# A change to a kernel

A Trainium2 kernel in Tile for eight cores. Each change is traced through the code before it is run; then its result is given, and at the end why.

## The inputs

From the reference program:

~~~python
kernel_name = 'mk_flamingo_gated_d1_seqx_r8_f01f62'
~~~

The reference program's inputs, by name, type and shape, before any split over the cores:

~~~text
x: bfloat16 [4, 256, 256]
fside_BxS2xS2_0: bfloat16 [4, 256, 256]
ctx_1024: bfloat16 [4, 256, 128]
g_xattn: bfloat16 [1]
g_ffn: bfloat16 [1]
L0_ffn_expert_wealth: bfloat16 [8]
L0_ffn_conf_W: bfloat16 [8, 256]
L0_ffn_conf_b: bfloat16 [8]
L0_ffn_base_gate: bfloat16 [256, 896]
L0_ffn_base_up: bfloat16 [256, 896]
L0_ffn_base_down: bfloat16 [896, 256]
L0_ffn_gate_A: bfloat16 [8, 256, 64]
L0_ffn_gate_B: bfloat16 [8, 64, 896]
L0_ffn_up_A: bfloat16 [8, 256, 64]
L0_ffn_up_B: bfloat16 [8, 64, 896]
L0_ffn_down_A: bfloat16 [8, 896, 64]
L0_ffn_down_B: bfloat16 [8, 64, 256]
~~~

## The kernel

This version passes the check below.

~~~python
import concourse.bass as bass
import concourse.tile as tile
from concourse import mybir
F32 = mybir.dt.float32
BF16 = mybir.dt.bfloat16
U32 = mybir.dt.uint32
ALU = mybir.AluOpType
ACTF = mybir.ActivationFunctionType
AX = mybir.AxisListType
EPS = 1e-6
LN_EPS = 1e-5
QMAX = 127.0
MAGIC = 12582912.0
SCALING = 0.25
NG = 3
GROUP = [list(range(8))]
def input_shard_spec():
    pair = ("core_a", "core_b")
    return {
        "x": (pair, None, None),
        "fside_BxS2xS2_0": (pair, None, None),
        "ctx_1024": (pair, None, None),
    }
def kernel(tc, ins, outs):
    nc = tc.nc
    with tc.tile_pool(name="sb", bufs=1) as sb, tc.tile_pool(
        name="ps", bufs=1, space=bass.MemoryType.PSUM
    ) as ps:
        every = sb.tile([128, 8, 256], BF16, name="every")
        mine = sb.tile([128, 256], BF16, name="mine")
        idf = sb.tile([128, 128], F32, name="idf")
        nc.gpsimd.memset(idf[:], 1.0)
        nc.gpsimd.affine_select(idf[:], idf[:], [[1, 128]], ALU.is_equal, 0.0, base=0, channel_multiplier=-1)
        with tc.collective(replica_groups=GROUP, shared_outs=[every[:]], sems=1) as cc:
            with tc.manual_schedule():
                body(tc, nc, ins, sb, ps, idf, mine)
            (recv,) = cc.sems
            inc = cc.remote_dma_broadcast_einops(every[:], mine[:], remote_sem=recv, repeat="R p f -> S p R f")
            cc.wait_inc(recv, inc, acquire=[every[:]])
        nc.sync.dma_start(out=outs[0][:].rearrange("b (h p) d -> p (b h) d", p=128), in_=every[:])
def body(tc, nc, ins, sb, ps, idf, mine):
    V, S, G, T, D = nc.vector, nc.scalar, nc.gpsimd, nc.tensor, nc.sync
    x = ins["x"][0]
    n = [0]
    def t(shape, dt=F32, name=None):
        n[0] += 1
        nm = name or f"t{n[0]}"
        return sb.tile(shape, dt, name=nm, tag=nm)
    nb = [0]
    def bank(shape, dt=F32, tag=None):
        n[0] += 1
        nb[0] += 1
        tag = tag or "b"
        return ps.tile(shape, dt, name=f"p{n[0]}", tag=tag, bufs=NG if tag == "g" else 8 - NG)
    xt = t([128, 2, 256], BF16, "xt")
    D.dma_start(out=xt[:], in_=x.rearrange("(j p) d -> p j d", p=128))
    wt = t([128, 2, 256], BF16, "wt")
    S.dma_start(out=wt[:], in_=ins["fside_BxS2xS2_0"][0].rearrange("(j p) d -> p j d", p=128))
    dwt = t([128, 2, 128], BF16, "dwt")
    S.dma_start(out=dwt[:], in_=ins["ctx_1024"][0].rearrange("(j p) d -> p j d", p=128))
    S.preload_act_table(ACTF.Silu)
    def load(name, shape, src):
        o = t(shape, BF16, name)
        D.dma_start(out=o[:], in_=src)
        return o
    cw = load("cw", [8, 256], ins["L0_ffn_conf_W"][:, :])
    gg = t([128, 2], BF16, "gg")
    D.dma_start(out=gg[:, 0:1], in_=ins["g_xattn"][:].partition_broadcast(128))
    D.dma_start(out=gg[:, 1:2], in_=ins["g_ffn"][:].partition_broadcast(128))
    bg = load("bg", [128, 2, 896], ins["L0_ffn_base_gate"][:].rearrange("(p k) i -> p k i", k=2))
    cb = load("cb", [128, 8], ins["L0_ffn_conf_b"][:].partition_broadcast(128))
    wea = load("wea", [128, 8], ins["L0_ffn_expert_wealth"][:].partition_broadcast(128))
    ga = t([128, 2, 8, 64], BF16, "ga")
    ua = t([128, 2, 8, 64], BF16, "ua")
    for o, nm in ((ga, "L0_ffn_gate_A"), (ua, "L0_ffn_up_A")):
        for k in range(2):
            D.dma_start(out=o[:, k], in_=ins[nm][:].rearrange("e (p k) r -> k p e r", k=2)[k])
    half = D.partition_id() % 2
    xo = load("xo", [128, 256], x[bass.ds(half * 128, 128), :])
    bu = load("bu", [128, 2, 896], ins["L0_ffn_base_up"][:].rearrange("(p k) i -> p k i", k=2))
    gb = load("gb", [128, 4, 896], ins["L0_ffn_gate_B"][:].flatten().rearrange("(j p i) -> p j i", p=128, i=896))
    ub = load("ub", [128, 4, 896], ins["L0_ffn_up_B"][:].flatten().rearrange("(j p i) -> p j i", p=128, i=896))
    da = t([128, 7, 8, 64], BF16, "da")
    for c in range(7):
        D.dma_start(out=da[:, c], in_=ins["L0_ffn_down_A"][:].rearrange("e (p c) r -> c p e r", c=7)[c])
    bd = load("bd", [128, 7, 256], ins["L0_ffn_base_down"][:].rearrange("(p c) h -> p c h", c=7))
    db = load("db", [128, 4, 256], ins["L0_ffn_down_B"][:].flatten().rearrange("(j p h) -> p j h", p=128, h=256))
    wu = t([128, 512], BF16, "wu")
    V.memset(wu[:], 1.0)
    vhalf = V.partition_id() % 2
    nhalf = t([128, 2], F32, "nhalf")
    V.memset(nhalf[:], -0.5)
    ones = t([128, 128], F32, "ones")
    V.memset(ones[:], 1.0)
    magic = t([128, 1], F32, "magic")
    V.memset(magic[:], MAGIC)
    ecol = t([128, 4], F32, "ecol")
    G.iota(ecol[0:64, :], [[2, 4]], base=0, channel_multiplier=0, allow_small_or_imprecise_dtypes=True)
    G.iota(ecol[64:128, :], [[2, 4]], base=1, channel_multiplier=0, allow_small_or_imprecise_dtypes=True)
    idb = t([128, 128], BF16, "idb")
    V.tensor_copy(idb[:], idf[:])
    primed = []
    def prime():
        g = bank([128, 2, 2, 128], tag="g")
        primed.append(g)
        T.matmul(g[:].rearrange("p a b c -> p (a b c)"), lhsT=wu[:, 0:128], rhs=wu[:], start=True, stop=True)
    def warm(k):
        for _ in range(k):
            T.matmul(primed[0][:, 0, 0], lhsT=wu[:, 0:128], rhs=wu[:, 0:128], start=False, stop=True, skip_group_check=True)
    def tr(o, i):
        T.transpose(o, i, (idf if i.dtype == F32 else idb)[: i.shape[0], : i.shape[0]])
    def row(o, col):
        T.transpose(o, col.broadcast_to([128, 128]), idf[:])
    def pow_nhalf(o, i):
        G.tensor_tensor(o, i, nhalf[:, 0 : i.shape[1]], ALU.pow)
    def absmax(o, i):
        V.tensor_reduce(o, i, AX.X, ALU.max, apply_absolute_value=True)
    def ln_stats(src, nt):
        st, mv, ve, rstd = t([128, nt, 6]), t([128, nt, 2]), t([128, nt]), t([128, nt])
        for j in range(nt):
            V.bn_stats(st[:, j, :], src[:, j, :])
        for j in range(nt):
            V.bn_aggr(mv[:, j, :], st[:, j, :])
        V.tensor_scalar(ve[:], mv[:, :, 1], LN_EPS, None, ALU.add)
        pow_nhalf(rstd[:], ve[:])
        return mv, rstd
    def scales(amax):
        k = amax.shape[1]
        sc, rc = t([128, k]), t([128, k])
        V.tensor_scalar(sc[:], amax, EPS, 1.0 / QMAX, ALU.max, ALU.mult)
        V.reciprocal(rc[:], sc[:])
        return sc, rc
    for _ in range(NG):
        prime()
    mv1, rstd1 = ln_stats(xt, 2)
    wTp = bank([128, 2, 256], BF16)
    warm(7)
    for c in range(2):
        for j in range(2):
            tr(wTp[:, c, j * 128 : (j + 1) * 128], wt[:, j, c * 128 : (c + 1) * 128])
    dTp = bank([128, 256], BF16)
    warm(3)
    for j in range(2):
        tr(dTp[:, j * 128 : (j + 1) * 128], dwt[:, j, :])
    cwp = bank([128, 2, 8], BF16)
    for k in range(2):
        T.transpose(cwp[:, k, :], cw[:, k::2], idb[:8, :8])
    aw1 = t([128, 2])
    absmax(aw1[:], wTp[:])
    wT1 = t([128, 2, 256], BF16)
    S.activation(wT1[:], wTp[:], ACTF.Copy)
    xn = t([128, 2, 256])
    for j in range(2):
        V.tensor_scalar(xn[:, j, :], xt[:, j, :], mv1[:, j, 0:1], rstd1[:, j : j + 1], ALU.subtract, ALU.mult)
    xTp = [bank([128, 256]) for _ in range(2)]
    warm(8)
    for j in range(2):
        for c in range(2):
            tr(xTp[c][:, j * 128 : (j + 1) * 128], xn[:, j, c * 128 : (c + 1) * 128])
    def recip_floor(aw, kc):
        raw, L = t([128, kc]), t([128, kc])
        V.tensor_scalar(aw[:], aw[:], EPS, None, ALU.max)
        V.reciprocal(raw[:], aw[:])
        V.tensor_scalar(L[:], raw[:], EPS, 1e-12, ALU.mult, ALU.max)
        return raw, L
    raw1, L1 = recip_floor(aw1, 2)
    ax1, r1, inv1, s1 = t([128, 2]), t([128, 2]), t([128, 2]), t([128, 2])
    for c in range(2):
        cs = slice(c, c + 1)
        absmax(ax1[:, cs], xTp[c][:])
        V.scalar_tensor_tensor(r1[:, cs], ax1[:, cs], raw1[:, cs], L1[:, cs], ALU.mult, ALU.max)
        pow_nhalf(inv1[:, cs], r1[:, cs])
    aw2 = t([128, 1])
    absmax(aw2[:], dTp[:])
    wT2 = t([128, 256], BF16)
    S.activation(wT2[:], dTp[:], ACTF.Copy)
    tg = t([128, 2])
    S.activation(tg[:], gg[:], ACTF.Tanh)
    raw2, L2 = recip_floor(aw2, 1)
    xsT = t([128, 2, 256])
    wsT = t([128, 2, 256])
    V.tensor_tensor(s1[:, 0:1], r1[:, 0:1], inv1[:, 0:1], ALU.mult)
    S.activation(xsT[:, 0, :], xTp[0][:], ACTF.Copy, scale=inv1[:, 0:1])
    V.tensor_scalar(wsT[:, 0, :], wT1[:, 0, :], s1[:, 0:1], None, ALU.mult)
    V.tensor_tensor(s1[:, 1:2], r1[:, 1:2], inv1[:, 1:2], ALU.mult)
    S.activation(xsT[:, 1, :], xTp[1][:], ACTF.Copy, scale=inv1[:, 1:2])
    V.tensor_scalar(wsT[:, 1, :], wT1[:, 1, :], s1[:, 1:2], None, ALU.mult)
    wb = bank([128, 2, 256])
    warm(26)
    xb = bank([128, 2, 256])
    for c in range(2):
        for dst, src in ((wb, wsT), (xb, xsT)):
            for j in range(2):
                tr(dst[:, j, c * 128 : (c + 1) * 128], src[:, c, j * 128 : (j + 1) * 128])
    amw, amx = t([128, 2]), t([128, 2])
    absmax(amw[:], wb[:])
    absmax(amx[:, 0:1], xb[:, 0, :])
    wsc, rw1 = t([128, 2]), t([128, 2])
    V.tensor_scalar(wsc[:], amw[:], EPS, 1.0 / QMAX, ALU.max, ALU.mult)
    absmax(amx[:, 1:2], xb[:, 1, :])
    V.reciprocal(rw1[:], wsc[:])
    xsc, rx1 = scales(amx[:])
    wqf = t([128, 2, 256])
    for j in range(2):
        S.activation(wqf[:, j, :], wb[:, j, :], ACTF.Identity, scale=rw1[:, j : j + 1], bias=magic[:])
    rxb = bank([128, 256])
    warm(18)
    for j in range(2):
        row(rxb[:, j * 128 : (j + 1) * 128], rx1[:, j : j + 1])
    qf = t([128, 2, 256])
    for c in range(2):
        V.tensor_tensor(qf[:, c, :], xsT[:, c, :], rxb[:], ALU.mult)
    wqp = bank([128, 2, 256])
    for j in range(2):
        for c in range(2):
            tr(wqp[:, c, j * 128 : (j + 1) * 128], wqf[:, j, c * 128 : (c + 1) * 128])
    xq = t([128, 2, 256], BF16)
    V.tensor_scalar(xq[:], qf[:], MAGIC, MAGIC, ALU.add, ALU.subtract)
    V.tensor_scalar(xq[:], xq[:], QMAX, -QMAX, ALU.min, ALU.max)
    wq = t([128, 2, 256], BF16)
    V.tensor_scalar(wq[:], wqp[:], MAGIC, QMAX, ALU.subtract, ALU.min)
    V.tensor_scalar(wq[:], wq[:], -QMAX, None, ALU.max)
    xsp = bank([128, 256])
    for j in range(2):
        row(xsp[:, j * 128 : (j + 1) * 128], xsc[:, j : j + 1])
    xsb = t([128, 256])
    S.activation(xsb[:], xsp[:], ACTF.Copy)
    hp = [bank([128, 256]) for _ in range(2)]
    warm(17)
    for m in range(2):
        for c in range(2):
            T.matmul(hp[m][:], lhsT=wq[:, c, m * 128 : (m + 1) * 128], rhs=xq[:, c, :], start=(c == 0), stop=(c == 1))
    gs, us = t([128, 256]), t([128, 256])
    sg = t([128, 256])
    V.scalar_tensor_tensor(gs[:], hp[0][:], wsc[:, 0:1], xsb[:], ALU.mult, ALU.mult)
    S.activation(sg[:], gs[:], ACTF.Silu)
    V.scalar_tensor_tensor(us[:], hp[1][:], wsc[:, 1:2], xsb[:], ALU.mult, ALU.mult)
    a = t([128, 256])
    V.tensor_tensor(a[:], sg[:], us[:], ALU.mult)
    ax2, r2, inv2, s2 = t([128, 1]), t([128, 1]), t([128, 1]), t([128, 1])
    absmax(ax2[:], a[:])
    V.scalar_tensor_tensor(r2[:], ax2[:], raw2[:], L2[:], ALU.mult, ALU.max)
    pow_nhalf(inv2[:], r2[:])
    cwT = t([128, 2, 8], F32, "cwT")
    V.tensor_copy(cwT[:], cwp[:])
    hwea = t([128, 8])
    V.tensor_scalar(hwea[:], wea[:], 0.5, None, ALU.mult)
    htg = t([128, 1])
    V.tensor_scalar(htg[:], tg[:, 1:2], 0.5, None, ALU.mult)
    csp = bank([128, 8])
    warm(26)
    for k in range(2):
        T.matmul(csp[:], lhsT=ones[:], rhs=cwT[:, k, :], start=(k == 0), stop=(k == 1))
    csum = t([128, 8])
    S.activation(csum[:], csp[:], ACTF.Copy)
    asT = t([128, 128])
    V.tensor_scalar(asT[:], a[:, bass.ds(vhalf * 128, 128)], inv2[:], None, ALU.mult)
    V.tensor_tensor(s2[:], r2[:], inv2[:], ALU.mult)
    dsT = t([128, 256])
    V.tensor_scalar(dsT[:], wT2[:], s2[:], None, ALU.mult)
    ab = bank([128, 128])
    warm(3)
    tr(ab[:], asT[:])
    dbk = bank([128, 2, 128])
    warm(2)
    for j in range(2):
        tr(dbk[:, j, :], dsT[:, j * 128 : (j + 1) * 128])
    ama, amd = t([128, 1]), t([128, 2])
    absmax(ama[:], ab[:])
    absmax(amd[:], dbk[:])
    asc, ra = t([128, 1]), t([128, 1])
    dsc, rd = t([128, 2]), t([128, 2])
    V.tensor_scalar(asc[:], ama[:], EPS, 1.0 / QMAX, ALU.max, ALU.mult)
    V.tensor_scalar(dsc[:], amd[:], EPS, 1.0 / QMAX, ALU.max, ALU.mult)
    V.reciprocal(rd[:], dsc[:])
    V.reciprocal(ra[:], asc[:])
    dqf = t([128, 2, 128])
    for j in range(2):
        S.activation(dqf[:, j, :], dbk[:, j, :], ACTF.Identity, scale=rd[:, j : j + 1], bias=magic[:])
    rab = bank([128, 128])
    warm(10)
    row(rab[:], ra[:])
    aqf = t([128, 128])
    V.tensor_tensor(aqf[:], asT[:], rab[:], ALU.mult)
    aq = t([128, 128], BF16)
    V.tensor_scalar(aq[:], aqf[:], MAGIC, MAGIC, ALU.add, ALU.subtract)
    V.tensor_scalar(aq[:], aq[:], QMAX, -QMAX, ALU.min, ALU.max)
    dqp = bank([128, 256])
    for j in range(2):
        tr(dqp[:, j * 128 : (j + 1) * 128], dqf[:, j, :])
    dq = t([128, 256], BF16)
    V.tensor_scalar(dq[:], dqp[:], MAGIC, QMAX, ALU.subtract, ALU.min)
    V.tensor_scalar(dq[:], dq[:], -QMAX, None, ALU.max)
    dsp = bank([128, 256])
    for j in range(2):
        row(dsp[:, j * 128 : (j + 1) * 128], dsc[:, j : j + 1])
    dsb = t([128, 256])
    S.activation(dsb[:], dsp[:], ACTF.Copy)
    cs2 = t([128, 1])
    V.tensor_tensor(cs2[:], asc[:], tg[:, 0:1], ALU.mult)
    op = bank([128, 256])
    warm(4)
    T.matmul(op[:], lhsT=aq[:], rhs=dq[:], start=True, stop=True)
    x1 = t([128, 1, 256])
    V.scalar_tensor_tensor(x1[:, 0, :], op[:], cs2[:], dsb[:], ALU.mult, ALU.mult)
    V.tensor_tensor(x1[:, 0, :], x1[:, 0, :], xo[:], ALU.add)
    warm(11)
    mv2, rstd2 = ln_stats(x1, 1)
    x1p = bank([128, 2, 128], tag="b")
    for k in range(2):
        tr(x1p[:, k, :], x1[:, 0, k::2])
    warm(8)
    x1T = t([128, 2, 128])
    S.activation(x1T[:], x1p[:], ACTF.Copy)
    cp = bank([128, 8], tag="b")
    for k in range(2):
        T.matmul(cp[:], lhsT=x1T[:, k, :], rhs=cwT[:, k, :], start=(k == 0), stop=(k == 1))
    xn2 = t([128, 256], BF16)
    V.tensor_scalar(xn2[:], x1[:, 0, :], mv2[:, 0, 0:1], rstd2[:], ALU.subtract, ALU.mult)
    x2p = bank([128, 2, 128], BF16, tag="b")
    warm(2)
    for k in range(2):
        tr(x2p[:, k, :], xn2[:, k::2])
    x2T = t([128, 2, 128], BF16)
    S.activation(x2T[:], x2p[:], ACTF.Copy)
    zb = t([128, 8])
    V.scalar_tensor_tensor(zb[:], csum[:], mv2[:, 0, 0:1], cp[:], ALU.mult, ALU.subtract, reverse1=True)
    V.scalar_tensor_tensor(zb[:], zb[:], rstd2[:], cb[:], ALU.mult, ALU.add)
    th = t([128, 8])
    S.activation(th[:], zb[:], ACTF.Tanh, scale=0.5)
    bids = t([128, 8])
    V.scalar_tensor_tensor(bids[:], th[:], 1.0, hwea[:], ALU.add, ALU.mult)
    m8, i8, idx = t([128, 8]), t([128, 8], U32), t([128, 2])
    V.max(m8[:], bids[:])
    V.max_index(i8[:], m8[:], bids[:])
    df, rw = t([128, 2]), t([128, 2])
    V.tensor_tensor(df[:, 0:1], m8[:, 0:1], m8[:, 1:2], ALU.subtract)
    V.tensor_tensor(df[:, 1:2], m8[:, 1:2], m8[:, 0:1], ALU.subtract)
    V.tensor_copy(idx[:], i8[:, 0:2])
    S.activation(rw[:], df[:], ACTF.Tanh, scale=0.5)
    V.tensor_scalar(rw[:], rw[:], 1.0, htg[:], ALU.add, ALU.mult)
    zT = []
    def zproj(A):
        zp = bank([128, 4, 128], tag="b")
        for j in range(4):
            for k in range(2):
                T.matmul(zp[:, j, :], lhsT=A[:, k, 2 * j : 2 * j + 2, :].rearrange("p e r -> p (e r)"), rhs=x2T[:, k, :], start=(j == 0 and k == 0), stop=(j == 3 and k == 1), skip_group_check=True)
        z = t([128, 4, 128], BF16)
        S.activation(z[:], zp[:], ACTF.Copy)
        zT.append(z)
    warm(4)
    zproj(ga)
    warm(3)
    ixp = bank([128, 256], tag="b")
    for s in range(2):
        row(ixp[:, s * 128 : (s + 1) * 128], idx[:, s : s + 1])
    ixr = t([128, 256], BF16)
    S.activation(ixr[:], ixp[:], ACTF.Copy)
    zproj(ua)
    mb = t([128, 4, 2, 128], BF16)
    for j in range(4):
        V.tensor_scalar(mb[:, j].rearrange("p s k -> p (s k)"), ixr[:], ecol[:, j : j + 1], SCALING, ALU.is_equal, ALU.mult)
    zm = [t([128, 4, 2, 128], BF16) for _ in range(2)]
    for m in range(2):
        V.tensor_tensor(zm[m][:], mb[:], zT[m][:].unsqueeze(2).broadcast_to([128, 4, 2, 128]), ALU.mult)
    wp = bank([128, 256], tag="b")
    for s in range(2):
        row(wp[:, s * 128 : (s + 1) * 128], rw[:, s : s + 1])
    wB = t([128, 2, 128], BF16)
    S.activation(wB[:], wp[:].rearrange("p (s k) -> p s k", s=2), ACTF.Copy)
    st = []
    for c in range(7):
        if c % 2 == 0:
            sb_ = bank([128, 2, 2, 128], tag="b")
        st.append(sb_[:, c % 2])
        for m, B in enumerate((bg, bu)):
            for k in range(2):
                T.matmul(sb_[:, c % 2, m], lhsT=B[:, k, c::7], rhs=x2T[:, k, :], start=(c % 2 == 0 and m == 0 and k == 0), stop=((c % 2 == 1 or c == 6) and m == 1 and k == 1), skip_group_check=True)
    gu, hw, hsum = [], [], []
    def seed(c):
        g = primed[c] if c < NG else bank([128, 2, 2, 128], tag="g")
        gu.append(g)
        S.activation(g[:], st[c].unsqueeze(2).broadcast_to([128, 2, 2, 128]), ACTF.Copy)
    def lora(c):
        for m, B in enumerate((gb, ub)):
            for j in range(4):
                T.matmul(gu[c][:, m], lhsT=B[:, j, c::7], rhs=zm[m][:, j], start=False, stop=(m == 1 and j == 3), skip_group_check=True)
        sl, slw, h = (t([128, 2, 128], BF16) for _ in range(3))
        S.activation(sl[:], gu[c][:, 0], ACTF.Silu)
        V.tensor_tensor(slw[:], sl[:], wB[:], ALU.mult)
        V.tensor_tensor(h[:], slw[:], gu[c][:, 1], ALU.mult)
        hs = t([128, 128], BF16)
        V.tensor_tensor(hs[:], h[:, 0, :], h[:, 1, :], ALU.add)
        hw.append(h)
        hsum.append(hs)
    def down(c, q):
        for j in (2 * q, 2 * q + 1):
            T.matmul(tp[q][:, j % 2, :], lhsT=da[:, c, 2 * j : 2 * j + 2, :].rearrange("p e r -> p (e r)"), rhs=hw[c][:], start=(c == 0 and j % 2 == 0), stop=(c == 6 and j % 2 == 1), skip_group_check=True)
    def base(c):
        T.matmul(yp[:], lhsT=hsum[c][:], rhs=bd[:, c, :], start=(c == 0), stop=False, skip_group_check=True)
    tm = t([128, 4, 256], BF16)
    def tmask(j):
        V.tensor_tensor(tm[:, j, :], tp[j // 2][:, j % 2, :], mb[:, j].rearrange("p s k -> p (s k)"), ALU.mult)
    for c in range(NG):
        seed(c)
    for c in range(4):
        lora(c)
        seed(c + NG)
    yp = bank([128, 256], tag="b")
    tp = [bank([128, 2, 256], tag="b") for _ in range(2)]
    for c in range(4):
        down(c, 0)
        down(c, 1)
        base(c)
        if c < 3:
            lora(c + 4)
            if c + 4 + NG < 7:
                seed(c + 4 + NG)
    down(4, 0)
    down(4, 1)
    down(5, 0)
    down(6, 0)
    tmask(0)
    tmask(1)
    down(5, 1)
    down(6, 1)
    tmask(2)
    tmask(3)
    base(4)
    base(5)
    base(6)
    for j in range(4):
        for s in range(2):
            T.matmul(yp[:], lhsT=tm[:, j, s * 128 : (s + 1) * 128], rhs=db[:, j, :], start=False, stop=(j == 3 and s == 1), skip_group_check=True)
    V.tensor_tensor(mine[:], yp[:], x1[:, 0, :], ALU.add)
~~~

## The check

Each version is built for the chip and then run in the instruction-level simulator with its race detector on. The run must end, and the outputs must be finite and agree with the reference within bounds. A version can fail by a data race, a semaphore race, a deadlock, NaN or inf, wrong values, a read of memory that it has not written, or a refusal by the build. The simulator fills memory that was never written with NaN and refuses most reads of bytes that still belong to an earlier tile. Tile gives a tile its slot at its first write; tiles of one tag take their slots in the order in which the code first writes them, while other ready work may be reordered; a deadlock over slots is found when the kernel is built.

## Change 1, to the kernel above

~~~diff
--- before.py
+++ after.py
@@ -1,6 +1,6 @@
 import concourse.bass as bass
 import concourse.tile as tile
-from concourse import mybir
+from concourse import dve_ops, mybir
 F32 = mybir.dt.float32
 BF16 = mybir.dt.bfloat16
 U32 = mybir.dt.uint32
@@ -88,12 +88,8 @@
     wu = t([128, 512], BF16, "wu")
     V.memset(wu[:], 1.0)
     vhalf = V.partition_id() % 2
-    nhalf = t([128, 2], F32, "nhalf")
-    V.memset(nhalf[:], -0.5)
     ones = t([128, 128], F32, "ones")
     V.memset(ones[:], 1.0)
-    magic = t([128, 1], F32, "magic")
-    V.memset(magic[:], MAGIC)
     ecol = t([128, 4], F32, "ecol")
     G.iota(ecol[0:64, :], [[2, 4]], base=0, channel_multiplier=0, allow_small_or_imprecise_dtypes=True)
     G.iota(ecol[64:128, :], [[2, 4]], base=1, channel_multiplier=0, allow_small_or_imprecise_dtypes=True)
@@ -111,25 +107,16 @@
         T.transpose(o, i, (idf if i.dtype == F32 else idb)[: i.shape[0], : i.shape[0]])
     def row(o, col):
         T.transpose(o, col.broadcast_to([128, 128]), idf[:])
-    def pow_nhalf(o, i):
-        G.tensor_tensor(o, i, nhalf[:, 0 : i.shape[1]], ALU.pow)
     def absmax(o, i):
         V.tensor_reduce(o, i, AX.X, ALU.max, apply_absolute_value=True)
     def ln_stats(src, nt):
-        st, mv, ve, rstd = t([128, nt, 6]), t([128, nt, 2]), t([128, nt]), t([128, nt])
+        st, mv, rstd = t([128, nt, 6]), t([128, nt, 2]), t([128, nt])
         for j in range(nt):
             V.bn_stats(st[:, j, :], src[:, j, :])
         for j in range(nt):
             V.bn_aggr(mv[:, j, :], st[:, j, :])
-        V.tensor_scalar(ve[:], mv[:, :, 1], LN_EPS, None, ALU.add)
-        pow_nhalf(rstd[:], ve[:])
+            G.tensor_scalar(rstd[:, j : j + 1], mv[:, j, 1:2], LN_EPS, -0.5, ALU.add, ALU.pow)
         return mv, rstd
-    def scales(amax):
-        k = amax.shape[1]
-        sc, rc = t([128, k]), t([128, k])
-        V.tensor_scalar(sc[:], amax, EPS, 1.0 / QMAX, ALU.max, ALU.mult)
-        V.reciprocal(rc[:], sc[:])
-        return sc, rc
     for _ in range(NG):
         prime()
     mv1, rstd1 = ln_stats(xt, 2)
@@ -145,102 +132,108 @@
     cwp = bank([128, 2, 8], BF16)
     for k in range(2):
         T.transpose(cwp[:, k, :], cw[:, k::2], idb[:8, :8])
-    aw1 = t([128, 2])
+    wa = t([128, 2, 256], BF16)
+    S.activation(wa[:], wt[:], ACTF.Abs)
+    da_ = t([128, 2, 128], BF16)
+    S.activation(da_[:], dwt[:], ACTF.Abs)
+    aw1, aw2 = t([128, 2]), t([128, 1])
     absmax(aw1[:], wTp[:])
-    wT1 = t([128, 2, 256], BF16)
-    S.activation(wT1[:], wTp[:], ACTF.Copy)
-    xn = t([128, 2, 256])
+    xn, xna = t([128, 2, 256]), t([128, 2, 256])
+    xTp = [bank([128, 257]) for _ in range(2)]
+    warm(8)
     for j in range(2):
         V.tensor_scalar(xn[:, j, :], xt[:, j, :], mv1[:, j, 0:1], rstd1[:, j : j + 1], ALU.subtract, ALU.mult)
-    xTp = [bank([128, 256]) for _ in range(2)]
-    warm(8)
-    for j in range(2):
         for c in range(2):
             tr(xTp[c][:, j * 128 : (j + 1) * 128], xn[:, j, c * 128 : (c + 1) * 128])
     def recip_floor(aw, kc):
-        raw, L = t([128, kc]), t([128, kc])
-        V.tensor_scalar(aw[:], aw[:], EPS, None, ALU.max)
-        V.reciprocal(raw[:], aw[:])
-        V.tensor_scalar(L[:], raw[:], EPS, 1e-12, ALU.mult, ALU.max)
-        return raw, L
-    raw1, L1 = recip_floor(aw1, 2)
-    ax1, r1, inv1, s1 = t([128, 2]), t([128, 2]), t([128, 2]), t([128, 2])
+        raw = t([128, kc])
+        V.tensor_scalar(raw[:], aw[:], EPS, None, ALU.max)
+        V.reciprocal(raw[:], raw[:])
+        return raw
+    def floor_into(o, aw):
+        V.tensor_scalar(o, aw, 1e-12, EPS, ALU.mult, ALU.max)
+    for c in range(2):
+        floor_into(xTp[c][:, 256:257], aw1[:, c : c + 1])
+    raw1 = recip_floor(aw1, 2)
+    S.activation(xna[:, 0, :], xn[:, 0, :], ACTF.Abs)
+    wT1 = t([128, 2, 256], BF16)
+    S.activation(wT1[:], wTp[:], ACTF.Copy)
+    S.activation(xna[:, 1, :], xn[:, 1, :], ACTF.Abs)
+    ax1, inv1, s1 = t([128, 2]), t([128, 2]), t([128, 2])
     for c in range(2):
         cs = slice(c, c + 1)
         absmax(ax1[:, cs], xTp[c][:])
-        V.scalar_tensor_tensor(r1[:, cs], ax1[:, cs], raw1[:, cs], L1[:, cs], ALU.mult, ALU.max)
-        pow_nhalf(inv1[:, cs], r1[:, cs])
-    aw2 = t([128, 1])
+        G.tensor_scalar(inv1[:, cs], ax1[:, cs], raw1[:, cs], -0.5, ALU.mult, ALU.pow)
     absmax(aw2[:], dTp[:])
+    raw2 = recip_floor(aw2, 1)
+    a = t([128, 257])
+    floor_into(a[:, 256:257], aw2[:])
     wT2 = t([128, 256], BF16)
     S.activation(wT2[:], dTp[:], ACTF.Copy)
     tg = t([128, 2])
     S.activation(tg[:], gg[:], ACTF.Tanh)
-    raw2, L2 = recip_floor(aw2, 1)
-    xsT = t([128, 2, 256])
-    wsT = t([128, 2, 256])
-    V.tensor_tensor(s1[:, 0:1], r1[:, 0:1], inv1[:, 0:1], ALU.mult)
-    S.activation(xsT[:, 0, :], xTp[0][:], ACTF.Copy, scale=inv1[:, 0:1])
-    V.tensor_scalar(wsT[:, 0, :], wT1[:, 0, :], s1[:, 0:1], None, ALU.mult)
-    V.tensor_tensor(s1[:, 1:2], r1[:, 1:2], inv1[:, 1:2], ALU.mult)
-    S.activation(xsT[:, 1, :], xTp[1][:], ACTF.Copy, scale=inv1[:, 1:2])
-    V.tensor_scalar(wsT[:, 1, :], wT1[:, 1, :], s1[:, 1:2], None, ALU.mult)
-    wb = bank([128, 2, 256])
-    warm(26)
-    xb = bank([128, 2, 256])
-    for c in range(2):
-        for dst, src in ((wb, wsT), (xb, xsT)):
-            for j in range(2):
-                tr(dst[:, j, c * 128 : (c + 1) * 128], src[:, c, j * 128 : (j + 1) * 128])
-    amw, amx = t([128, 2]), t([128, 2])
-    absmax(amw[:], wb[:])
-    absmax(amx[:, 0:1], xb[:, 0, :])
-    wsc, rw1 = t([128, 2]), t([128, 2])
-    V.tensor_scalar(wsc[:], amw[:], EPS, 1.0 / QMAX, ALU.max, ALU.mult)
-    absmax(amx[:, 1:2], xb[:, 1, :])
+    def smooth(o, ax, raw, inv):
+        V.scalar_tensor_tensor(o, ax, raw, inv, ALU.mult, ALU.mult)
+    xsT, wsT = t([128, 2, 256]), t([128, 2, 256])
+    invb, sbk = bank([128, 256]), bank([128, 256])
+    warm(20)
+    for c in range(2):
+        cs = slice(c, c + 1)
+        row(invb[:, c * 128 : (c + 1) * 128], inv1[:, cs])
+        smooth(s1[:, cs], ax1[:, cs], raw1[:, cs], inv1[:, cs])
+        S.activation(xsT[:, c, :], xTp[c][:, 0:256], ACTF.Copy, scale=inv1[:, cs])
+        row(sbk[:, c * 128 : (c + 1) * 128], s1[:, cs])
+        S.activation(wsT[:, c, :], wT1[:, c, :], ACTF.Copy, scale=s1[:, cs])
+    junk = t([128, 256])
+    def row_scale(o, mag, rows):
+        V.tensor_tensor_reduce(junk[:, 0 : mag.shape[-1]], mag, rows, 1.0 / QMAX, EPS / QMAX, ALU.mult, ALU.max, o)
+    def quant(o, v, rows):
+        V.custom_op(dve_ops.TENSOR_MUL_SAT, out=o, in0=v, in1=rows, s0=QMAX, s1=-QMAX)
+    def rnd(o, v):
+        V.tensor_scalar(o, v, MAGIC, MAGIC, ALU.add, ALU.subtract)
+    xsc, rx1, wsc, rw1 = t([128, 2]), t([128, 2]), t([128, 2]), t([128, 2])
+    for j in range(2):
+        row_scale(xsc[:, j : j + 1], xna[:, j, :], invb[:])
+    row_scale(wsc[:, 0:1], wa[:, 0, :], sbk[:])
+    V.reciprocal(rx1[:], xsc[:])
+    row_scale(wsc[:, 1:2], wa[:, 1, :], sbk[:])
     V.reciprocal(rw1[:], wsc[:])
-    xsc, rx1 = scales(amx[:])
-    wqf = t([128, 2, 256])
-    for j in range(2):
-        S.activation(wqf[:, j, :], wb[:, j, :], ACTF.Identity, scale=rw1[:, j : j + 1], bias=magic[:])
-    rxb = bank([128, 256])
-    warm(18)
-    for j in range(2):
-        row(rxb[:, j * 128 : (j + 1) * 128], rx1[:, j : j + 1])
-    qf = t([128, 2, 256])
-    for c in range(2):
-        V.tensor_tensor(qf[:, c, :], xsT[:, c, :], rxb[:], ALU.mult)
-    wqp = bank([128, 2, 256])
-    for j in range(2):
-        for c in range(2):
-            tr(wqp[:, c, j * 128 : (j + 1) * 128], wqf[:, j, c * 128 : (c + 1) * 128])
-    xq = t([128, 2, 256], BF16)
-    V.tensor_scalar(xq[:], qf[:], MAGIC, MAGIC, ALU.add, ALU.subtract)
-    V.tensor_scalar(xq[:], xq[:], QMAX, -QMAX, ALU.min, ALU.max)
-    wq = t([128, 2, 256], BF16)
-    V.tensor_scalar(wq[:], wqp[:], MAGIC, QMAX, ALU.subtract, ALU.min)
-    V.tensor_scalar(wq[:], wq[:], -QMAX, None, ALU.max)
-    xsp = bank([128, 256])
-    for j in range(2):
-        row(xsp[:, j * 128 : (j + 1) * 128], xsc[:, j : j + 1])
+    rxb, rwb, xsp = bank([128, 256]), bank([128, 256]), bank([128, 256])
+    warm(10)
+    for b, col in ((rxb, rx1), (rwb, rw1), (xsp, xsc)):
+        for j in range(2):
+            row(b[:, j * 128 : (j + 1) * 128], col[:, j : j + 1])
     xsb = t([128, 256])
     S.activation(xsb[:], xsp[:], ACTF.Copy)
+    qx, qw = t([128, 2, 256]), t([128, 2, 256])
+    xq, wq = t([128, 2, 256], BF16), t([128, 2, 256], BF16)
+    for c in range(2):
+        quant(qx[:, c, :], xsT[:, c, :], rxb[:])
+    for c in range(2):
+        rnd(xq[:, c, :], qx[:, c, :])
+    for c in range(2):
+        quant(qw[:, c, :], wsT[:, c, :], rwb[:])
+    for c in range(2):
+        rnd(wq[:, c, :], qw[:, c, :])
     hp = [bank([128, 256]) for _ in range(2)]
-    warm(17)
+    warm(12)
     for m in range(2):
         for c in range(2):
             T.matmul(hp[m][:], lhsT=wq[:, c, m * 128 : (m + 1) * 128], rhs=xq[:, c, :], start=(c == 0), stop=(c == 1))
-    gs, us = t([128, 256]), t([128, 256])
-    sg = t([128, 256])
+    gs, us, sg = t([128, 256]), t([128, 256]), t([128, 256])
     V.scalar_tensor_tensor(gs[:], hp[0][:], wsc[:, 0:1], xsb[:], ALU.mult, ALU.mult)
     S.activation(sg[:], gs[:], ACTF.Silu)
     V.scalar_tensor_tensor(us[:], hp[1][:], wsc[:, 1:2], xsb[:], ALU.mult, ALU.mult)
-    a = t([128, 256])
-    V.tensor_tensor(a[:], sg[:], us[:], ALU.mult)
-    ax2, r2, inv2, s2 = t([128, 1]), t([128, 1]), t([128, 1]), t([128, 1])
+    for k, off in ((0, vhalf * 128), (1, 128 - vhalf * 128)):
+        V.tensor_tensor(a[:, k * 128 : (k + 1) * 128], sg[:, bass.ds(off, 128)], us[:, bass.ds(off, 128)], ALU.mult)
+    ax2, inv2, s2 = t([128, 1]), t([128, 1]), t([128, 1])
     absmax(ax2[:], a[:])
-    V.scalar_tensor_tensor(r2[:], ax2[:], raw2[:], L2[:], ALU.mult, ALU.max)
-    pow_nhalf(inv2[:], r2[:])
+    G.tensor_scalar(inv2[:], ax2[:], raw2[:], -0.5, ALU.mult, ALU.pow)
+    aTp = bank([128, 128])
+    warm(12)
+    tr(aTp[:], a[:, 0:128])
+    aTa = t([128, 128])
+    S.activation(aTa[:], aTp[:], ACTF.Abs)
     cwT = t([128, 2, 8], F32, "cwT")
     V.tensor_copy(cwT[:], cwp[:])
     hwea = t([128, 8])
@@ -248,58 +241,42 @@
     htg = t([128, 1])
     V.tensor_scalar(htg[:], tg[:, 1:2], 0.5, None, ALU.mult)
     csp = bank([128, 8])
-    warm(26)
     for k in range(2):
         T.matmul(csp[:], lhsT=ones[:], rhs=cwT[:, k, :], start=(k == 0), stop=(k == 1))
     csum = t([128, 8])
     S.activation(csum[:], csp[:], ACTF.Copy)
-    asT = t([128, 128])
-    V.tensor_scalar(asT[:], a[:, bass.ds(vhalf * 128, 128)], inv2[:], None, ALU.mult)
-    V.tensor_tensor(s2[:], r2[:], inv2[:], ALU.mult)
-    dsT = t([128, 256])
-    V.tensor_scalar(dsT[:], wT2[:], s2[:], None, ALU.mult)
-    ab = bank([128, 128])
-    warm(3)
-    tr(ab[:], asT[:])
-    dbk = bank([128, 2, 128])
-    warm(2)
-    for j in range(2):
-        tr(dbk[:, j, :], dsT[:, j * 128 : (j + 1) * 128])
-    ama, amd = t([128, 1]), t([128, 2])
-    absmax(ama[:], ab[:])
-    absmax(amd[:], dbk[:])
-    asc, ra = t([128, 1]), t([128, 1])
-    dsc, rd = t([128, 2]), t([128, 2])
-    V.tensor_scalar(asc[:], ama[:], EPS, 1.0 / QMAX, ALU.max, ALU.mult)
-    V.tensor_scalar(dsc[:], amd[:], EPS, 1.0 / QMAX, ALU.max, ALU.mult)
+    asT, dsT = t([128, 128]), t([128, 256])
+    smooth(s2[:], ax2[:], raw2[:], inv2[:])
+    inv2b, s2b = bank([128, 128]), bank([128, 128])
+    warm(4)
+    row(inv2b[:], inv2[:])
+    row(s2b[:], s2[:])
+    S.activation(asT[:], a[:, 0:128], ACTF.Copy, scale=inv2[:])
+    S.activation(dsT[:], wT2[:], ACTF.Copy, scale=s2[:])
+    asc, ra, dsc, rd = t([128, 1]), t([128, 1]), t([128, 2]), t([128, 2])
+    row_scale(asc[:], aTa[:], inv2b[:])
+    row_scale(dsc[:, 0:1], da_[:, 0, :], s2b[:])
+    V.reciprocal(ra[:], asc[:])
+    row_scale(dsc[:, 1:2], da_[:, 1, :], s2b[:])
     V.reciprocal(rd[:], dsc[:])
-    V.reciprocal(ra[:], asc[:])
-    dqf = t([128, 2, 128])
-    for j in range(2):
-        S.activation(dqf[:, j, :], dbk[:, j, :], ACTF.Identity, scale=rd[:, j : j + 1], bias=magic[:])
-    rab = bank([128, 128])
-    warm(10)
+    cs2 = t([128, 1])
+    V.tensor_tensor(cs2[:], asc[:], tg[:, 0:1], ALU.mult)
+    rab, rdb, dsp = bank([128, 128]), bank([128, 256]), bank([128, 256])
+    warm(6)
     row(rab[:], ra[:])
-    aqf = t([128, 128])
-    V.tensor_tensor(aqf[:], asT[:], rab[:], ALU.mult)
-    aq = t([128, 128], BF16)
-    V.tensor_scalar(aq[:], aqf[:], MAGIC, MAGIC, ALU.add, ALU.subtract)
-    V.tensor_scalar(aq[:], aq[:], QMAX, -QMAX, ALU.min, ALU.max)
-    dqp = bank([128, 256])
-    for j in range(2):
-        tr(dqp[:, j * 128 : (j + 1) * 128], dqf[:, j, :])
-    dq = t([128, 256], BF16)
-    V.tensor_scalar(dq[:], dqp[:], MAGIC, QMAX, ALU.subtract, ALU.min)
-    V.tensor_scalar(dq[:], dq[:], -QMAX, None, ALU.max)
-    dsp = bank([128, 256])
-    for j in range(2):
-        row(dsp[:, j * 128 : (j + 1) * 128], dsc[:, j : j + 1])
+    for b, col in ((rdb, rd), (dsp, dsc)):
+        for j in range(2):
+            row(b[:, j * 128 : (j + 1) * 128], col[:, j : j + 1])
     dsb = t([128, 256])
     S.activation(dsb[:], dsp[:], ACTF.Copy)
-    cs2 = t([128, 1])
-    V.tensor_tensor(cs2[:], asc[:], tg[:, 0:1], ALU.mult)
+    aqf, dqf = t([128, 128]), t([128, 256])
+    aq, dq = t([128, 128], BF16), t([128, 256], BF16)
+    quant(aqf[:], asT[:], rab[:])
+    quant(dqf[:], dsT[:], rdb[:])
+    rnd(aq[:], aqf[:])
+    rnd(dq[:], dqf[:])
     op = bank([128, 256])
-    warm(4)
+    warm(6)
     T.matmul(op[:], lhsT=aq[:], rhs=dq[:], start=True, stop=True)
     x1 = t([128, 1, 256])
     V.scalar_tensor_tensor(x1[:, 0, :], op[:], cs2[:], dsb[:], ALU.mult, ALU.mult)
~~~

### Trace

1. Hunks in order.
- Import: adds `dve_ops`.
- Constants: `nhalf` and `magic` go, and so do `pow_nhalf` and `scales`. `ln_stats` now issues a GpSimd `tensor_scalar` per `j`, writing `rstd`.
- First block: adds `wa`, `da_`, `xna`, `junk`. `xTp` grows to [128,257] with column 256 written by Vector. `wb`, `xb`, `wqp` are replaced by `invb`, `sbk`, `rwb` (tag "b"). Adds `row_scale`, `quant`, `rnd`.
- Middle: `a` becomes [128,257], filled own half first; adds `aTp`.
- Second block: `ab`, `dbk`, `dqp` are replaced by `inv2b`, `s2b`, `rdb`.

2. Does any removed name survive? `magic` was used as bias only for `wqf` and `dqf`, both removed. `nhalf` was used only in `pow_nhalf`, whose three call sites are rewritten. `scales` was called only for `xsc`. `r1`, `L1`, `r2`, `L2` have no remaining reader. `raw1` and `raw2` now receive one tile from `recip_floor`. The later part uses `x1`, `cwT`, `csum`, `hwea`, `htg`, and all are still written. `da_` does not collide with `da`.

3. GpSimd operands: `G.tensor_scalar(inv1[:, cs], ax1[:, cs], raw1[:, cs], -0.5, ALU.mult, ALU.pow)`. The Trainium skill's PSUM page bars GpSimd from PSUM. `ax1`, `raw1`, `inv1`, `mv` and `rstd` come from `t(...)`, hence SBUF. In `ln_stats`, column `j` of `rstd` is written from `mv[:, j, 1:2]`, with the add of LN_EPS and then the power. `rstd1` gets columns 0 and 1, `rstd2` gets column 0. Every column read is written.

4. Column 256 of `xTp`: a [128,257] fp32 tile takes 1028 bytes of the 2048-byte bank. Four transposes fill columns 0 to 255, then `floor_into(xTp[c][:, 256:257], aw1[:, c : c + 1])` writes fp32 from Vector. Then `absmax(ax1[:, cs], xTp[c][:])` reads all 257 columns, each written. Could PE and Vector collide in the bank? They touch one tile, and same-bank accesses by two engines to one tensor are serialised by Tile. The Scalar reads of `xTp[c][:, 0:256]` follow under the same tracking. A flag clear by a transpose leaves data alone, and the transposes come first anyway.

5. Is the floor the same value? Old: r = max(ax·raw, max(raw·EPS, 1e-12)). New: max(ax, 1e-12·aw, EPS)·raw. With aw above EPS, aw·raw is 1, so the terms match: 1e-12 and EPS·raw. Below EPS, the EPS term dominates both forms. The base is positive, so the power gives no NaN. `aw1` is no longer clamped in place; `floor_into` reads the raw value, as this algebra needs. `smooth` gives ax·raw·inv, the old r·inv.

6. Slots of tag "b": 8 − 3 = 5. First writes: `wTp`, `dTp`, `cwp`, `xTp0`, `xTp1` fill them.
- `invb` needs `wTp` gone: its readers, `absmax(aw1)` and the `wT1` copy, precede and wait on nothing later.
- `sbk` needs `dTp` gone: `absmax(aw2)` and the `wT2` copy precede the rows.
- `rxb`, `rwb`: `xTp0`, `xTp1` end at the `xsT` copies, whose input `inv1` comes from GpSimd.
- `xsp`: `invb` ends at the `xsc` reductions, which `rx1` already requires.
- `hp0`, `hp1`: `sbk` ends at the `wsc` reductions, and `xsp` or `rxb` frees after the `xsb` copy or the quantisation; the matmuls wait for `xq` and `wq` anyway.
- `cwp` is held until `V.tensor_copy(cwT[:], cwp[:])`. While it is held, `aTp` takes a slot left by `rxb`, `rwb` or `xsp`, all finished.
- `csp`, `inv2b`, `s2b`, `rab`, `rdb`, `dsp`, `op`: `aTp` ends at `aTa`, `csp` at `csum`, `inv2b` at `asc`, `s2b` at `dsc`. At most five are needed at once, and each release depends on work earlier in the code.

No cycle appears.

7. Engine order if the code order is kept: Scalar does `wa`, `da_`, `xna` 0, `wT1`, `xna` 1, `wT2`, `tg`. Those need only loads, `xn` and the early transposes. Vector does `absmax(aw1)`, then `xn` and the floors. PE needs `xn` for `xTp`, and Vector's `absmax(ax1)` needs PE. No wait points backwards.

8. Is the row scale on the right axis? `row(invb[:, c*128...], inv1[:, cs])` lays feature c·128+q along columns in every partition. `xna[:, j, :]` has tokens on partitions and the same 256 features, so `xsc[:, j]` is per token. `wa[:, j, :]` times `sbk` gives a per-output scale. Both `c` halves are written before the reductions read 256 columns. The reduction starts at EPS/QMAX with products scaled by 1/QMAX, which equals max(amax, EPS)/QMAX. `junk` is reused only as Vector's discarded output.

9. Quantisation: `xsT[:, c, :]` has tokens along columns, matching `rxb`; `wsT[:, c, :]` has outputs along columns, matching `rwb`. `wq[:, c, m*128...]` keeps the layout the transposed `wqp` had. Clamping to ±127 before the magic round gives the same integers as rounding and then clamping. Each `quant` and `row_scale` has one PSUM input, so the skill's one-PSUM-tensor limit for a Vector instruction holds. The body of `TENSOR_MUL_SAT` is not printed; its name and `s0=QMAX, s1=-QMAX` fit a saturated product.

10. The halves of `a`: `vhalf`=0 gives offsets 0 and 128; `vhalf`=1 gives 128 and 0. So `a[:, 0:128]` is the core's own half and 128..255 the other. Column 256 is set earlier by `floor_into(a[:, 256:257], aw2[:])`. `absmax(ax2[:], a[:])` therefore sees the same maximum over all tokens, and both offsets stay inside 256. Whether `128 - vhalf * 128` is accepted as an expression is not visible in the printed lines.

11. Down projection: `aTp` puts own tokens on partitions, and `inv2b` holds features along columns, so `asc` is [128,1] per token, as `cs2` needs. `da_[:, j, :]` times `s2b` gives `dsc[:, j]` per output; `rdb` and `dsp` lay out 256 outputs matching `dsT` and `dsb`. `aq` and `dq` enter `op` in the old shapes. `junk[:, 0:128]` matches the 128-wide operands.

12. Weighing: no race, missing write, slot cycle or changed arithmetic was found. Residual risk is a build refusal at the custom op, the reduction's positional arguments or the offset expression. The riskiest new access is the 257-column read of `xTp`, closed by `floor_into(xTp[c][:, 256:257], ...)` before it. The forecast is a pass.

Verdict before the run: it passes the check (chance of passing: 80 in 100).

### Result

The version was refused by the build.

~~~text
AssertionError: tensor_scalar on nc.gpsimd: op0=add and op1=pow must each be one of bypass, add, subtract, mult, max, min, is_equal, is_gt, is_ge, is_le, is_lt, the Pool engine's TENSOR_SCALAR op set (neuron-cc: NCC_IXCG966 "Instruction engine check failed (Pool)"; a bit-vector op pair is a Vector-engine-only form there, NCC_IBIR766). not_equal and the bit-vector ops run on nc.vector.tensor_scalar; divide, pow, mod and abs_max on neither engine's tensor_scalar
~~~

## Trying a fix

The build refuses a GpSimd `tensor_scalar` with op0=add and op1=pow. That is `G.tensor_scalar(rstd[:, j : j + 1], mv[:, j, 1:2], LN_EPS, -0.5, ALU.add, ALU.pow)`, first traced for `ln_stats(xt, 2)`. The message lists the Pool op set, which lacks pow, and adds that Vector's `tensor_scalar` lacks it too. Change 1 set this off by folding the add and the power into one instruction. The `inv1` and `inv2` lines carry the same slip with mult and pow, and would be refused next. A repair has to supply the power by an accepted form. The passing kernel used `G.tensor_tensor` with ALU.pow against `nhalf`, so `nhalf` and `pow_nhalf` return, and Vector forms each base first. Moving the lines to Vector would not help.

~~~diff
--- before.py
+++ after.py
@@ -89,4 +89,6 @@
     V.memset(wu[:], 1.0)
     vhalf = V.partition_id() % 2
+    nhalf = t([128, 2], F32, "nhalf")
+    V.memset(nhalf[:], -0.5)
     ones = t([128, 128], F32, "ones")
     V.memset(ones[:], 1.0)
@@ -108,13 +110,16 @@
     def row(o, col):
         T.transpose(o, col.broadcast_to([128, 128]), idf[:])
+    def pow_nhalf(o, i):
+        G.tensor_tensor(o, i, nhalf[:, 0 : i.shape[1]], ALU.pow)
     def absmax(o, i):
         V.tensor_reduce(o, i, AX.X, ALU.max, apply_absolute_value=True)
     def ln_stats(src, nt):
-        st, mv, rstd = t([128, nt, 6]), t([128, nt, 2]), t([128, nt])
+        st, mv, ve, rstd = t([128, nt, 6]), t([128, nt, 2]), t([128, nt]), t([128, nt])
         for j in range(nt):
             V.bn_stats(st[:, j, :], src[:, j, :])
         for j in range(nt):
             V.bn_aggr(mv[:, j, :], st[:, j, :])
-            G.tensor_scalar(rstd[:, j : j + 1], mv[:, j, 1:2], LN_EPS, -0.5, ALU.add, ALU.pow)
+        V.tensor_scalar(ve[:], mv[:, :, 1], LN_EPS, None, ALU.add)
+        pow_nhalf(rstd[:], ve[:])
         return mv, rstd
     for _ in range(NG):
@@ -160,9 +165,10 @@
     S.activation(wT1[:], wTp[:], ACTF.Copy)
     S.activation(xna[:, 1, :], xn[:, 1, :], ACTF.Abs)
-    ax1, inv1, s1 = t([128, 2]), t([128, 2]), t([128, 2])
+    ax1, r1, inv1, s1 = t([128, 2]), t([128, 2]), t([128, 2]), t([128, 2])
     for c in range(2):
         cs = slice(c, c + 1)
         absmax(ax1[:, cs], xTp[c][:])
-        G.tensor_scalar(inv1[:, cs], ax1[:, cs], raw1[:, cs], -0.5, ALU.mult, ALU.pow)
+        V.tensor_tensor(r1[:, cs], ax1[:, cs], raw1[:, cs], ALU.mult)
+        pow_nhalf(inv1[:, cs], r1[:, cs])
     absmax(aw2[:], dTp[:])
     raw2 = recip_floor(aw2, 1)
@@ -227,7 +233,8 @@
     for k, off in ((0, vhalf * 128), (1, 128 - vhalf * 128)):
         V.tensor_tensor(a[:, k * 128 : (k + 1) * 128], sg[:, bass.ds(off, 128)], us[:, bass.ds(off, 128)], ALU.mult)
-    ax2, inv2, s2 = t([128, 1]), t([128, 1]), t([128, 1])
+    ax2, r2, inv2, s2 = t([128, 1]), t([128, 1]), t([128, 1]), t([128, 1])
     absmax(ax2[:], a[:])
-    G.tensor_scalar(inv2[:], ax2[:], raw2[:], -0.5, ALU.mult, ALU.pow)
+    V.tensor_tensor(r2[:], ax2[:], raw2[:], ALU.mult)
+    pow_nhalf(inv2[:], r2[:])
     aTp = bank([128, 128])
     warm(12)
~~~

All three powers now use the `G.tensor_tensor` form of the passing kernel, and their bases are small SBUF tiles written by Vector just before. The new tiles take only a few bytes per partition, and PSUM slots are unchanged. The floors keep the bases positive. What remains is what the refusal may have hidden: the arguments of `tensor_tensor_reduce`, the custom op `TENSOR_MUL_SAT`, and the offset `128 - vhalf * 128`. These are unproven, but a pass is more likely than not. Chance of passing: 77 in 100.

The patched version passed the check.

The pass confirms that pow was the refused op and that the build takes the custom op, the reduction's arguments and the offset; the patched version was not run on a chip. The patch cures the fault for the check. It gives up the fused power at three sites, and in `ln_stats` the separate instruction for each column of `rstd`. "The floors keep the bases positive" holds for `r1` and `r2`; `ve` relies on LN_EPS. No hunk was tested alone.

## Why change 1 failed

The deciding rule comes from the message: each op of a GpSimd `tensor_scalar` has to be in the Pool engine's set for that instruction, whatever memory the operands lie in. Before the change these lines were protected by the split: Vector formed the base (in `ln_stats` the add was a Vector `tensor_scalar`, for `r1` and `r2` it was a `scalar_tensor_tensor`), and the power was a GpSimd `tensor_tensor` in `pow_nhalf`, a form that the build accepts.

On a chip. The build refuses this version, so no program exists and nothing reaches a chip.

The trace in hindsight. Step 3 went wrong. It quoted the `inv1` call, checked only that the operands lie in SBUF and that every column of `rstd` that is read is written, and took the op pair to be legal on that engine. Steps 1 and 2 had noted that `pow_nhalf` was removed and its call sites rewritten, but did not ask why its power was a `G.tensor_tensor` against a column filled with -0.5. That form, beside an `ln_stats` that did its add in a separate `V.tensor_scalar`, was a hint that `pow` might not be available in `tensor_scalar`; the op list itself appears only in the message.

Step 12 did name a build refusal as the residual risk, but placed it at the custom op, the reduction's arguments or the offset expression. The patched version leaves all three untouched and passes, so none of them was a fault. The slot count of five in step 6 and the floor algebra in step 5 stand. Step 5 was wrong in saying that the algebra needs the unclamped `aw1`: with max(aw, EPS) in its place the floor comes out the same, since 1e-12·EPS lies below EPS.

To carry over. When a change fuses a two-instruction sequence into one instruction, check each ALU op against the set that this instruction accepts on this engine; a power accepted in `tensor_tensor` on GpSimd is not thereby accepted in `tensor_scalar`.
